# A change to a kernel

A Trainium2 kernel in Tile for eight cores. Each change is traced through the code before it is run; then its result is given, and at the end why.

## The inputs

The reference program's inputs, by name, type and shape, before any split over the cores:

~~~text
x: bfloat16 [1, 384, 384, 128]
L0_conv_norm_g: bfloat16 [128]
L0_conv_norm_b: bfloat16 [128]
L0_conv_Wl: bfloat16 [128, 128]
L0_conv_bl: bfloat16 [128]
L0_conv_Wlg: bfloat16 [128, 128]
L0_conv_blg: bfloat16 [128]
L0_conv_Wr: bfloat16 [128, 128]
L0_conv_br: bfloat16 [128]
L0_conv_Wrg: bfloat16 [128, 128]
L0_conv_brg: bfloat16 [128]
L0_conv_onorm_g: bfloat16 [128]
L0_conv_onorm_b: bfloat16 [128]
L0_conv_Wout: bfloat16 [128, 128]
L0_conv_bout: bfloat16 [128]
L0_conv_Wg: bfloat16 [128, 128]
L0_conv_bg: bfloat16 [128]
L1_conv_W_left: bfloat16 [128, 128]
L1_conv_b_left: bfloat16 [128]
L1_conv_W_right: bfloat16 [128, 128]
L1_conv_b_right: bfloat16 [128]
L1_conv_W_gate: bfloat16 [128, 128]
L1_conv_b_gate: bfloat16 [128]
L1_conv_W_eq: bfloat16 [128, 128]
L1_conv_b_eq: bfloat16 [128]
L1_conv_W_out: bfloat16 [128, 128]
L1_conv_b_out: bfloat16 [128]
L1_conv_ln_scale: bfloat16 [128]
L1_conv_ln_bias: bfloat16 [128]
~~~

## The kernel

This version passes the check below.

~~~python
import contextlib
from concourse import mybir
from concourse.kernels.custom_comms.operand import get_peer_info
from concourse.libnrt import PhysicalAddress, logical_to_physical_core_id
from concourse.masks import make_identity
BF = mybir.dt.bfloat16
F32 = mybir.dt.float32
I32 = mybir.dt.int32
ALU = mybir.AluOpType
ACT = mybir.ActivationFunctionType
GROUPS = [list(range(8))]
ENG = mybir.EngineType
ORDERED = {ENG.PE, ENG.Activation, ENG.DVE}
N = 384
C = 128
ROWS = 48
NB = 4
RB = 12
EPS = 1e-5
MAGIC = 0x5F3759DF
NZ = 6
def input_shard_spec():
    return {"x": (None, ("core_a", "core_b", "hbm"), None, None)}
def _pa(arm, rank):
    logical = arm.logical - arm.logical % 8 + rank
    return PhysicalAddress.from_phys(logical_to_physical_core_id(logical, arm.node_id_4), node_id=arm.node_id_4)
def _variance(E, pool, st, v, n, tag):
    d = pool.tile([128, n], F32, tag=tag + "d", name=tag + "d")
    m = pool.tile([128, n], F32, tag=tag + "m", name=tag + "m")
    return [
        lambda: E.tensor_tensor(d, st[:, :, 1], st[:, :, 4], ALU.subtract),
        lambda: E.scalar_tensor_tensor(m, st[:, :, 2], EPS * C, st[:, :, 5], ALU.add, ALU.add),
        lambda: E.scalar_tensor_tensor(d, d, 0.25, d, ALU.mult, ALU.mult),
        lambda: E.scalar_tensor_tensor(v, m, 1.0 / C, d, ALU.mult, ALU.add),
    ]
def _rsqrt(E, pool, v, rstd, n, tag):
    i = pool.tile([128, n], I32, tag=tag + "i", name=tag + "i")
    y = pool.tile([128, n], F32, tag=tag + "y", name=tag + "y")
    t = pool.tile([128, n], F32, tag=tag + "t", name=tag + "t")
    def newton(out):
        return [
            lambda: E.tensor_tensor(t, y, y, ALU.mult),
            lambda: E.scalar_tensor_tensor(t, t, -0.5, v, ALU.mult, ALU.mult),
            lambda: E.scalar_tensor_tensor(out, t, 1.5, y, ALU.add, ALU.mult),
        ]
    return [
        lambda: E.tensor_scalar(i, v.bitcast(I32), 1, None, ALU.logical_shift_right),
        lambda: E.tensor_scalar(y.bitcast(I32), i, -1, MAGIC, ALU.mult, ALU.add),
    ] + newton(y) + newton(rstd)
def _moments(E, pool, st, nm, rstd, n, tag):
    v = pool.tile([128, n], F32, tag=tag + "v", name=tag + "v")
    steps = _variance(E, pool, st, v, n, tag)
    return steps[:1] + [lambda: E.tensor_tensor(nm, st[:, :, 1], st[:, :, 4], ALU.add)] + steps[1:] + [
        lambda: E.tensor_scalar(nm, nm, -0.5, None, ALU.mult)] + _rsqrt(E, pool, v, rstd, n, tag)
def _weave(main, chain):
    main, chain = list(main), list(chain)
    n, done = len(main), 0
    for k, one in enumerate(main):
        one()
        upto = -(-len(chain) * (k + 1) // n)
        for step in chain[done:upto]:
            step()
        done = upto
    for step in chain[done:]:
        step()
def kernel(tc, ins, outs):
    nc = tc.nc
    x, out = ins["x"], outs[0]
    V, S, G, T = nc.vector, nc.scalar, nc.gpsimd, nc.tensor
    NP = ROWS // 2
    with contextlib.ExitStack() as es, contextlib.ExitStack() as es_p1:
        const = es.enter_context(tc.sbuf_pool(name="const", bufs=1))
        big = es.enter_context(tc.sbuf_pool(name="big", bufs=1))
        lrp = es.enter_context(tc.sbuf_pool(name="lrp", bufs=1))
        LB = 8 * 48 * RB * 2
        L = [lrp.tile([128, 8, 3, 16, RB], BF, name=f"L{b}", offset=b * LB) for b in range(NB)]
        Rr = big.tile([128, 48, 3, 8, NB, 4], BF, name="Rr")
        sx = const.tile([128, ROWS], F32, name="sx")
        p1 = es_p1.enter_context(tc.sbuf_pool(name="p1", bufs=2, reuse_waits="tile"))
        X = [p1.tile([128, 4, 3, 128], BF, name=f"X{k}", bufs=1) for k in range(ROWS // 4)]
        def xrow(r):
            return X[r // 4][:, r % 4]
        def load_x(k):
            nc.sync.dma_start(out=X[k].rearrange("p r s c -> p r (s c)"),
                              in_=x[0, 4 * k:4 * k + 4].rearrange("r (p s) c -> p r (s c)", s=3))
        load_x(0)
        ident = const.tile([128, 128], BF, name="ident")
        make_identity(nc, ident)
        ones = const.tile([128, 1], BF, name="ones")
        V.memset(ones, 1.0)
        Wcat = const.tile([128, 512], BF, name="Wcat")
        Wout = const.tile([128, 128], BF, name="Wout")
        Wg = const.tile([128, 128], BF, name="Wg")
        Wle = const.tile([128, 128], BF, name="Wle")
        Wgate = const.tile([128, 128], BF, name="Wgate")
        WrF = const.tile([128, 128], F32, name="WrF")
        WoC = const.tile([128, 128], BF, name="WoC")
        CC = const.tile([128, 128], BF, name="CC")
        lnsb = const.tile([128, 2, 128], BF, name="lnsb")
        vec = const.tile([128, 16], F32, name="vec")
        bo, bgx, ble, bgt, b384, bout1 = (vec[:, k:k + 1] for k in range(6))
        warm = const.tile([128, 1], BF, name="warm")
        S.activation(warm, ones, ACT.Sigmoid)
        groups = [(0, 2), (2, 4), (4, 8)] + [(8, 12)] + [(a, a + 6) for a in range(12, ROWS, 6)]
        gst = {}
        def group_of(r):
            return next(k for k, (a, e) in enumerate(groups) if a <= r < e)
        def stats_rows(rows):
            main, chain = [], []
            for r in rows:
                g = group_of(r)
                r0, r1 = groups[g]
                if g not in gst:
                    gst[g] = [p1.tile([128, 18] + k, F32, name=nme, bufs=4)
                              for nme, k in (("st", [6]), ("nm", []), ("rstd", []))]
                st, nm, rstd = gst[g]
                for s in range(3):
                    main.append(lambda o=st[:, (r - r0) * 3 + s], i=xrow(r)[:, s]: V.bn_stats(o, i))
                if r == r1 - 1:
                    nt = 3 * (r1 - r0)
                    chain += _moments(V, p1, st[:, 0:nt], nm[:, 0:nt], rstd[:, 0:nt], nt, f"a{nt}_")
            return main, chain
        for rows in (range(0, 2), range(2, 4)):
            main, chain = stats_rows(rows)
            if rows[0] == 0:
                _weave(main, [])
                first = chain
            else:
                _weave(main, first)
                first = chain
        with tc.sbuf_pool(name="prep", bufs=1) as pp, tc.psum_pool(name="prepp", bufs=1) as pps:
            vrow = pp.tile([2, 128], BF, name="vrow")
            raw = pp.tile([128, 4, 128], BF, name="raw")
            brow = pp.tile([1, 4, 128], BF, name="brow")
            for k, nme in enumerate(("norm_g", "norm_b")):
                nc.scalar.dma_start(out=vrow[k:k + 1, :], in_=ins["L0_conv_" + nme][None, :])
            for k, nme in enumerate(("Wl", "Wr", "Wlg", "Wrg")):
                (nc.sync if k % 2 else nc.scalar).dma_start(out=raw[:, k], in_=ins["L0_conv_" + nme][:, :])
            for k, nme in enumerate(("bl", "br", "blg", "brg")):
                (nc.sync if k % 2 else nc.scalar).dma_start(out=brow[:, k], in_=ins["L0_conv_" + nme][None, :])
            vps = pps.tile([128, 2], BF, name="vps")
            T.transpose(vps, vrow, ident[0:2, 0:2])
            vc = pp.tile([128, 2], F32, name="vc")
            V.tensor_copy(vc, vps)
            A0 = pp.tile([128, 128], BF, name="A0")
            G.affine_select(out=A0, in_=ident, pattern=[[0, 128]], compare_op=ALU.is_gt,
                            fill=-1.0, base=127, channel_multiplier=-1)
            M = pp.tile([128, 128], BF, name="M")
            V.tensor_scalar(M, A0, vc[:, 0:1], None, ALU.mult)
            V.tensor_copy(M[:, 127:128], vc[:, 1:2])
            e127 = pp.tile([1, 128], BF, name="e127")
            V.memset(e127, 0.0)
            V.memset(e127[:, 127:128], 1.0)
            wps = pps.tile([128, 512], F32, name="wps")
            T.matmul(wps, M, raw.rearrange("c g h -> c (g h)"), start=True, stop=False)
            T.matmul(wps, e127, brow.rearrange("c g h -> c (g h)"), start=False, stop=True)
            V.tensor_copy(Wcat, wps)
        for k in range(1, ROWS // 4):
            load_x(k)
        late = _late_loads(nc, p1, ins)
        with tc.psum_pool(name="ps1", bufs=2, reuse_waits="tile") as ps1:
            zbuf = [p1.tile([128, 6, 128], BF, name=f"z{k}", bufs=1) for k in range(NZ)]
            for zb in zbuf:
                G.memset(zb[:, :, 127:128], 1.0)
            last = {}
            def normalise(t):
                r = 2 * t
                g = group_of(r)
                st, nm, rstd = gst[g]
                z = zbuf[t % NZ]
                for k in range(6):
                    rr = r + k // 3
                    i = (rr - groups[g][0]) * 3 + k % 3
                    eng = V if t == 0 and k % 2 else G
                    inst = eng.tensor_scalar(z[:, k, 0:127], xrow(rr)[:, k % 3, 0:127],
                                             nm[:, i:i + 1], rstd[:, i:i + 1], ALU.add, ALU.mult)
                last[G] = inst
            zTs = {}
            def transpose(t):
                r = 2 * t
                z = zbuf[t % NZ]
                zfull = ps1.tile([128, 8, 128], BF, name="zps")
                zps = zfull[:, 0:6]
                sxp = zfull[:, 6:8].rearrange("p a b -> p (a b)").bitcast(F32)
                for k in range(6):
                    T.transpose(zps[:, k], z[:, k], ident)
                for k in range(6):
                    T.matmul(sxp[:, k // 3:k // 3 + 1], xrow(r + k // 3)[:, k % 3], ones,
                             start=(k % 3 == 0), stop=(k % 3 == 2))
                zTs[t] = p1.tile([128, 6, 128], BF, name="zT")
                S.copy(zTs[t], zps)
                S.copy(sx[:, r:r + 2], sxp[:, 0:2])
            def project(t, LRs):
                r = 2 * t
                todo = []
                def gated(o, a, g):
                    last[V] = V.tensor_tensor(o, a, g, ALU.mult)
                zT = zTs[t]
                for q in range(2):
                    rr = r + q
                    pos = (rr % RB % 3) * 4 + rr % RB // 3
                    pr = ps1.tile([128, 3, 512], F32, name="pr")
                    for k in range(3):
                        T.matmul(pr[:, k], zT[:, 3 * q + k], Wcat, start=True, stop=True)
                    sg = p1.tile([128, 3, 256], BF, name="sg")
                    last[S] = S.activation(sg, pr[:, :, 256:512], ACT.Sigmoid)
                    lin = pr[:, :, 0:256]
                    if q:
                        lin = p1.tile([128, 3, 256], BF, name="lin")
                        S.copy(lin, pr[:, :, 0:256])
                    todo.append(lambda o=LRs[:, :, :, :, :, pos].rearrange("p l d s h -> p s (l d) h"),
                                a=lin.rearrange("p s (m h) -> p s m h", h=16),
                                g=sg.rearrange("p s (m h) -> p s m h", h=16): gated(o, a, g))
                return todo
            def exchange(b, LRs):
                Rt = p1.tile([128, 8, 3, 16, RB], BF, name="Rt")
                with tc.collective(replica_groups=GROUPS, shared_outs=[Rt, L[b]], sems=2) as cc:
                    inc = [cc.remote_dma_broadcast_einops(
                        dst.rearrange("p e s h r -> p e (s h r)"),
                        LRs[:, k].rearrange("p e s h r -> p e (s h r)"),
                        remote_sem=cc.sems[k], rearrange="R p S f -> S p R f")
                        for k, dst in ((1, Rt), (0, L[b]))]
                    cc.wait_inc(cc.sems[1], inc[0], acquire=[Rt])
                    cc.wait_inc(cc.sems[0], inc[1], acquire=[L[b]])
                return Rt
            def reorder(b, Rt, late):
                for sp, E in enumerate((G, V, S)):
                    with tc.issue_after(last[E].ins) if late else contextlib.nullcontext():
                        (E.copy if E is S else E.tensor_copy)(
                            Rr[:, :, sp, :, b, :],
                            Rt[:, :, :, :, sp * 4:sp * 4 + 4].rearrange("p e s h u -> p (s h) e u"))
            LRs, Rts = {}, {}
            ahead, chain = 4, first
            with tc.manual_schedule(engines=ORDERED):
                normalise(0)
                for t in range(-2, NP):
                    if t >= 0 and t % 6 == 0:
                        LRs[t // 6] = p1.tile([128, 2, 8, 3, 16, RB], BF, name="LRs")
                    upto = min(ROWS, ahead + (4 if t < 0 else 2))
                    main, chain_next = stats_rows(range(ahead, upto))
                    ahead = upto
                    if t >= 0:
                        main += project(t, LRs[t // 6])
                    if 0 <= t + 1 < NP:
                        transpose(t + 1)
                    _weave(main, chain)
                    chain = chain_next
                    if 0 < t + 2 < NP:
                        normalise(t + 2)
                    if t >= 6 and t % 6 == 1:
                        Rts[t // 6 - 1] = exchange(t // 6 - 1, LRs[t // 6 - 1])
                    if t >= 6 and t % 6 == 5:
                        reorder(t // 6 - 1, Rts[t // 6 - 1], True)
                Rts[NB - 1] = exchange(NB - 1, LRs[NB - 1])
                _late_weights(nc, p1, ps1, late, ident, Wout, Wg, Wle, Wgate, WrF, WoC, CC, lnsb,
                              bo, bgx, ble, bgt, b384, bout1)
                reorder(NB - 1, Rts[NB - 1], False)
        es_p1.close()
        with tc.sbuf_pool(name="p2", bufs=2, reuse_waits="tile") as p2, \
                tc.psum_pool(name="ps2", bufs=1, reuse_waits="tile") as ps2:
            crs, css, stats, xrs, subs = {}, {}, {}, {}, {}
            P = [{} for _ in range(ROWS // 2)]
            def bank2():
                return ps2.tile([128, 2, 512], F32, name="mm", bufs=3)
            def einsum_group(b, i):
                if i == 0:
                    css[b] = p2.tile([128, 8, RB, 3, 16], BF, name="cs", bufs=1)
                sp, half = i // 2, i % 2
                ep = bank2()
                for hl in range(8):
                    h = half * 8 + hl
                    for s in range(3):
                        T.matmul(ep[:, hl // 4, hl % 4 * 96:hl % 4 * 96 + 96],
                                 Rr[:, s * 16 + h, sp].rearrange("p e b u -> p (e b u)"),
                                 L[b][:, :, s, h, :], start=(s == 0), stop=(s == 2))
                for c in range(2):
                    dst = css[b][:, :, :, sp, half * 8 + c * 4:half * 8 + c * 4 + 4].rearrange("p d r l -> p (d r) l")
                    src = ep[:, c, 0:384].rearrange("p (l f) -> p f l", l=4)
                    (V.tensor_copy if (b == 0 and c) else S.copy)(dst, src)
            def core_exchange(b):
                cs = css[b]
                cr = p2.tile([128, 8, RB, 3, 16], BF, name="cr", bufs=3)
                with tc.collective(replica_groups=GROUPS, shared_outs=[cr], sems=1) as cc:
                    inc = cc.remote_dma_broadcast_einops(
                        cr.rearrange("p d r s h -> p d (r s h)"),
                        cs.rearrange("p d r s h -> p d (r s h)"),
                        remote_sem=cc.sems[0], rearrange="R p S f -> S p R f")
                    cc.wait_inc(cc.sems[0], inc, acquire=[cr])
                crs[b] = cr
                stats[b] = (p2.tile([128, RB * 3, 6], F32, name="st2"),
                            p2.tile([128, RB * 3], F32, name="nm2"),
                            p2.tile([128, RB * 3], F32, name="rstd2"))
            dve, chains = [], []
            def core_stats(b, lo, hi):
                st, nm, rstd = stats[b]
                main = [lambda t=t: V.bn_stats(st[:, t], crs[b][:, :, t // 3, t % 3, :]) for t in range(lo, hi)]
                return main
            def core_moments(b, lo, hi):
                st, nm, rstd = stats[b]
                return _moments(V, p2, st[:, lo:hi], nm[:, lo:hi], rstd[:, lo:hi], hi - lo, "b")
            def where(t):
                k = t // 2
                return k // 3, k % 3, t % 2
            def load(k):
                b, sub = k // 3, k % 3
                xrs[k] = p2.tile([128, 4, 3, 128], BF, name="xr", bufs=3)
                i0 = RB * b + sub
                nc.sync.dma_start(out=xrs[k].rearrange("p r s c -> p r (s c)"),
                                  in_=x[0, i0:i0 + 10:3].rearrange("r (p s) c -> p r (s c)", s=3))
            def mm(W, rhs):
                ps = bank2()
                for q in range(2):
                    T.matmul(ps[:, q, 0:N], W, rhs[:, q], start=True, stop=True)
                return ps
            def stage_a(t):
                b, sub, rp = where(t)
                d = P[t]
                xps = ps2.tile([128, 2, 3, 128], BF, name="tp", bufs=2)
                for q in range(2):
                    for s in range(3):
                        T.transpose(xps[:, q, s], xrs[t // 2][:, rp * 2 + q, s], ident)
                d["xT"] = xT = p2.tile([128, 2, N], BF, name="xT", bufs=6)
                S.activation(xT, xps.rearrange("h q s p -> h q (s p)"), ACT.Identity, bias=bout1)
            def stage_g0(t):
                d = P[t]
                gp = mm(Wg, d["xT"])
                d["g"] = p2.tile([128, 2, N], BF, name="g_", bufs=5)
                S.activation(d["g"], gp[:, :, 0:N], ACT.Sigmoid, bias=bgx)
            def stage_n(t):
                b, sub, rp = where(t)
                st, nm, rstd = stats[b]
                P[t]["n"] = n_ = p2.tile([128, 2, 3, 128], BF, name="n_", bufs=3)
                for q in range(2):
                    pos = sub * 4 + rp * 2 + q
                    for s in range(3):
                        i = pos * 3 + s
                        G.tensor_scalar(n_[:, q, s].rearrange("p (e h) -> p e h", e=8), crs[b][:, :, pos, s, :],
                                        nm[:, i:i + 1], rstd[:, i:i + 1], ALU.add, ALU.mult)
            def stage_b(t):
                n_ = P[t]["n"]
                nps = ps2.tile([128, 2, 3, 128], BF, name="tp", bufs=2)
                for q in range(2):
                    for s in range(3):
                        T.transpose(nps[:, q, s], n_[:, q, s], ident)
                P[t]["nT"] = p2.tile([128, 2, N], BF, name="nT")
                S.copy(P[t]["nT"], nps.rearrange("h q s p -> h q (s p)"))
            def stage_c(t):
                d = P[t]
                zo = mm(Wout, d["nT"])
                d["sz"] = p2.tile([128, 2], F32, name="sz", bufs=3)
                d["zg"] = p2.tile([128, 2, N], BF, name="zg", bufs=7)
                for q in range(2):
                    dve.append(lambda q=q: V.scalar_tensor_tensor(
                        d["zg"][:, q], zo[:, q, 0:N], bo, d["g"][:, q], ALU.add, ALU.mult,
                        accum_out=d["sz"][:, q:q + 1]))
                d["x1"] = p2.tile([128, 2, N], BF, name="x1", bufs=7)
                dve.append(lambda: V.tensor_tensor(d["x1"], d["zg"], d["xT"], ALU.add))
            def stage_d(t):
                d = P[t]
                gt = mm(Wgate, d["x1"])
                gs = p2.tile([128, 2, N], BF, name="gs")
                S.activation(gs, gt[:, :, 0:N], ACT.Sigmoid, bias=bgt)
                le = mm(Wle, d["x1"])
                rsp = le[:, 1, N:N + 2]
                b, sub, rp = where(t)
                i0 = b * RB + sub + rp * 6
                T.matmul(rsp, WrF, sx[:, i0:i0 + 4:3], start=True, stop=False)
                T.matmul(rsp, WrF, d["sz"], start=False, stop=True)
                d["y"] = y = d["zg"]
                rs = p2.tile([128, 2], F32, name="rs")
                d["Wi"] = p2.tile([128, 2, 128], BF, name="Wi", bufs=5)
                dve.append(lambda: V.tensor_scalar(rs, rsp, b384, None, ALU.add))
                dve.append(lambda: V.scalar_tensor_tensor(y, le[:, :, 0:N], ble, gs, ALU.add, ALU.mult))
                for q in range(2):
                    dve.append(lambda q=q: V.tensor_scalar(d["Wi"][:, q], WoC, rs[:, q:q + 1], None, ALU.mult))
            def finals(t):
                d = P[t]
                fin = bank2()
                for q in range(2):
                    for s in range(3):
                        f = fin[:, q, s * 128:s * 128 + 128]
                        T.matmul(f, d["y"][:, q, s * 128:s * 128 + 128], d["Wi"][:, q], start=True, stop=False)
                        T.matmul(f, d["x1"][:, q, s * 128:s * 128 + 128], CC, start=False, stop=True)
                return fin
            def stage_e(t):
                k, rp = t // 2, t % 2
                if rp == 0:
                    subs[k] = (p2.tile([128, 6, 6], F32, name="st3"), p2.tile([128, 6], F32, name="sq"))
                st, sq = subs[k]
                fin = finals(t)
                for i in range(6):
                    f = fin[:, i // 3, i % 3 * 128:i % 3 * 128 + 128]
                    if rp == 0:
                        dve.append(lambda i=i, f=f: V.bn_stats(st[:, i], f))
                    else:
                        junk = p2.tile([128, 128], BF, name="junk")
                        S.activation(junk, f, ACT.Square, accum_out=sq[:, i:i + 1])
            def stage_f(k):
                st, sq = subs[k]
                v = p2.tile([128, 2, 6], F32, name="v3")
                rs3 = p2.tile([128, 12], F32, name="rs3")
                subs[k] = (rs3, p2.tile([128, 12, 128], BF, name="o", bufs=3))
                chains.extend(_variance(V, p2, st, v[:, 0], 6, "f"))
                chains.append(lambda: V.tensor_scalar(v[:, 1], sq, 1.0 / C, EPS, ALU.mult, ALU.add))
                chains.extend(_rsqrt(V, p2, v.rearrange("p a b -> p (a b)"), rs3, 12, "f"))
            def stage_g(t):
                rs3, o = subs[t // 2]
                rp = t % 2
                fin = finals(t)
                o = o[:, rp * 6:rp * 6 + 6]
                for q in range(2):
                    for s in range(3):
                        S.activation(o[:, q * 3 + s], fin[:, q, s * 128:s * 128 + 128], ACT.Copy,
                                     scale=rs3[:, rp * 6 + q * 3 + s:rp * 6 + q * 3 + s + 1])
                G.tensor_tensor(o, o, lnsb[:, 0:1].to_broadcast([128, 6, 128]), ALU.mult)
                G.tensor_tensor(o, o, lnsb[:, 1:2].to_broadcast([128, 6, 128]), ALU.add)
            def send(k):
                o = subs[k][1].rearrange("p (r s) c -> p r (s c)", s=3)
                b, sub = k // 3, k % 3
                if k % 2:
                    land = lrp.tile([128, 7, 4, N], BF, name=f"land{k}", offset=0)
                else:
                    land = p2.tile([128, 7, 4, N], BF, name="land", bufs=1)
                def rows(r):
                    i0 = ROWS * r + RB * b + sub
                    return out[0, i0:i0 + 10:3].rearrange("u (p s) c -> p u (s c)", s=3)
                with tc.collective(replica_groups=GROUPS, shared_outs=[land], sems=1, stream="land",
                                   alternate_barrier_sems=True) as cc:
                    for arm in tc.SwitchCoreId([mybir.EngineType.Pool, mybir.EngineType.SP], n=128):
                        me = arm.logical % 8
                        if me == 0:
                            cc.wait_entry_barrier(synchronizes=[land])
                            total = sum(bin(get_peer_info(_pa(arm, r), arm.pa).peer_dma_mask).count("1")
                                        for r in range(1, 8))
                            cc.wait_inc(cc.sems[0], total, acquire=[land])
                            nc.sync.dma_start(out=rows(0), in_=o)
                            for r in range(1, 8):
                                nc.sync.dma_start(out=rows(r), in_=land[:, r - 1])
                        else:
                            peer = get_peer_info(arm.pa, _pa(arm, 0))
                            cc.remote_dma(land[:, me - 1], o, remote_sem=cc.sems[0],
                                          pid=peer.peer_pid, routing_id=peer.peer_routing_id,
                                          dma_engine_mask=peer.peer_dma_mask)
            LEAD = 4
            load(0)
            load(1)
            load(2)
            with tc.manual_schedule(engines=ORDERED):
                for i in range(6):
                    einsum_group(0, i)
                core_exchange(0)
                stage_a(0)
                for t in range(LEAD):
                    stage_a(t + 1) if t + 1 < LEAD else None
                    stage_g0(t) if t + 1 < LEAD else None
                for i in range(6):
                    einsum_group(1, i)
                core_exchange(1)
                _weave(core_stats(0, 0, 12), [])
                _weave(core_stats(0, 12, 36), core_moments(0, 0, 12))
                _weave([], core_moments(0, 12, 36))
                stage_n(0)
                for t in range(NP + 8):
                    nb, i = t // 6 + 1, t % 6
                    if nb < NB and i:
                        lo, hi = ((0, 0), (0, 9), (9, 18), (18, 27), (27, 36), (36, 36))[i]
                        dve.extend(core_stats(nb, lo, hi))
                        if i == 5:
                            chains.extend(core_moments(nb, 0, 36))
                    if 1 <= t < NP + 1:
                        stage_c(t - 1)
                    if 3 <= t < NP + 3:
                        stage_d(t - 3)
                    if t < NP:
                        stage_b(t)
                    if t + LEAD - 1 < NP:
                        stage_g0(t + LEAD - 1)
                    if t + LEAD < NP:
                        stage_a(t + LEAD)
                        if t % 2 == 1 and (t + LEAD) // 2 + 1 < 12:
                            load((t + LEAD) // 2 + 1)
                    if 7 <= t < NP + 7:
                        stage_g(t - 7)
                    if 4 <= t < NP + 4:
                        stage_e(t - 4)
                    if t >= 6 and t % 2 == 0 and t // 2 - 3 < 12:
                        stage_f(t // 2 - 3)
                    if t < 6:
                        einsum_group(2 + t // 3, t % 3 * 2)
                        einsum_group(2 + t // 3, t % 3 * 2 + 1)
                    _weave(dve, chains)
                    dve.clear()
                    chains.clear()
                    if t + 1 < NP:
                        stage_n(t + 1)
                    if t == 3:
                        core_exchange(2)
                    if t == 6:
                        core_exchange(3)
                    if t >= 9 and t % 2 == 1:
                        send((t - 9) // 2)
def _late_loads(nc, pp, ins):
    cols = ("L0_conv_onorm_g", "L0_conv_onorm_b", "L0_conv_bout", "L0_conv_bg", "L1_conv_b_left",
            "L1_conv_b_right", "L1_conv_b_gate", "L1_conv_b_eq", "L1_conv_b_out")
    vrow = pp.tile([9, 128], BF, name="vrow2", bufs=1)
    for k, nme in enumerate(cols):
        nc.sync.dma_start(out=vrow[k:k + 1, :], in_=ins[nme][None, :])
    w5 = pp.tile([128, 7, 128], BF, name="w5", bufs=1)
    for k, nme in enumerate(("L0_conv_Wout", "L0_conv_Wg", "L1_conv_W_left", "L1_conv_W_eq",
                             "L1_conv_W_gate", "L1_conv_W_out", "L1_conv_W_right")):
        nc.sync.dma_start(out=w5[:, k], in_=ins[nme][:, :])
    lnrow = pp.tile([1, 2, 128], BF, name="lnrow", bufs=1)
    nc.sync.dma_start(out=lnrow[:, 0], in_=ins["L1_conv_ln_scale"][None, :])
    nc.sync.dma_start(out=lnrow[:, 1], in_=ins["L1_conv_ln_bias"][None, :])
    return vrow, w5, lnrow
def _late_weights(nc, pp, pps, late, ident, Wout, Wg, Wle, Wgate, WrF, WoC, CC, lnsb,
                  bo, bgx, ble, bgt, b384, bout1):
    V, T = nc.vector, nc.tensor
    vrow, w5, lnrow = late
    psb = pps.tile([128, 8, 128], BF, name="zps").rearrange("p a b -> p (a b)")
    ps = psb.bitcast(F32)
    T.transpose(psb[:, 0:9], vrow, ident[0:9, 0:9])
    vb = pp.tile([128, 9], BF, name="vb")
    V.tensor_copy(vb, psb[:, 0:9])
    vc = pp.tile([128, 9], F32, name="vc2")
    V.tensor_copy(vc, vb)
    og, ob, bout0, bg0, bl1, br1, bgate1, beq1, bo1 = (vc[:, k:k + 1] for k in range(9))
    onesr = pp.tile([1, 128], BF, name="onesr")
    V.memset(onesr, 1.0)
    T.matmul(ps[:, 256:512], onesr, lnrow.rearrange("a b c -> a (b c)"), start=True, stop=True)
    V.tensor_copy(lnsb, ps[:, 256:512].rearrange("p (b c) -> p b c", b=2))
    V.tensor_scalar(Wout, w5[:, 0], og, None, ALU.mult)
    V.tensor_copy(Wg, w5[:, 1])
    V.tensor_tensor(Wle, w5[:, 2], w5[:, 3], ALU.add)
    V.tensor_copy(Wgate, w5[:, 4])
    V.tensor_copy(WrF, w5[:, 6])
    for k, (W, j) in enumerate(((w5[:, 0], 1), (Wg, 8), (Wle, 8), (Wgate, 8))):
        T.matmul(ps[:, 64 + k:65 + k], W, vb[:, j:j + 1], start=True, stop=True)
    V.tensor_tensor(bo, ps[:, 64:65], bout0, ALU.add)
    V.tensor_tensor(bgx, bg0, ps[:, 65:66], ALU.subtract)
    V.tensor_tensor(ble, bl1, beq1, ALU.add)
    V.tensor_tensor(ble, ble, ps[:, 66:67], ALU.subtract)
    V.tensor_tensor(bgt, bgate1, ps[:, 67:68], ALU.subtract)
    V.tensor_scalar(b384, br1, float(N), None, ALU.mult)
    V.tensor_copy(bout1, bo1)
    V.tensor_scalar(CC, ident, -1.0 / C, None, ALU.add)
    woT = pp.tile([128, 128], BF, name="woT")
    T.transpose(psb[:, 0:128], w5[:, 5], ident)
    V.tensor_copy(woT, psb[:, 0:128])
    T.matmul(ps[:, 128:256], woT, CC, start=True, stop=True)
    V.tensor_copy(WoC, ps[:, 128:256])
~~~

## The check

Each version is built for the chip and then run in the instruction-level simulator with its race detector on. The run must end, and the outputs must be finite and agree with the reference within bounds. A version can fail by a data race, a semaphore race, a deadlock, NaN or inf, wrong values, a read of memory that it has not written, or a refusal by the build. The simulator fills memory that was never written with NaN and refuses most reads of bytes that still belong to an earlier tile. Tile gives a tile its slot at its first write; tiles of one tag take their slots in the order in which the code first writes them, while other ready work may be reordered; a deadlock over slots is found when the kernel is built.

## Change 1, to the kernel above

~~~diff
--- before.py
+++ after.py
@@ -10,7 +10,7 @@
 ACT = mybir.ActivationFunctionType
 GROUPS = [list(range(8))]
 ENG = mybir.EngineType
-ORDERED = {ENG.PE, ENG.Activation, ENG.DVE}
+ORDERED = {ENG.PE, ENG.Activation, ENG.DVE, ENG.Pool}
 N = 384
 C = 128
 ROWS = 48
@@ -63,6 +63,12 @@
         done = upto
     for step in chain[done:]:
         step()
+class _Opened:
+    def __init__(self, manager):
+        self.manager = manager
+        self.cc = manager.__enter__()
+    def close(self):
+        self.manager.__exit__(None, None, None)
 def kernel(tc, ins, outs):
     nc = tc.nc
     x, out = ins["x"], outs[0]
@@ -162,7 +168,6 @@
             zbuf = [p1.tile([128, 6, 128], BF, name=f"z{k}", bufs=1) for k in range(NZ)]
             for zb in zbuf:
                 G.memset(zb[:, :, 127:128], 1.0)
-            last = {}
             def normalise(t):
                 r = 2 * t
                 g = group_of(r)
@@ -172,9 +177,8 @@
                     rr = r + k // 3
                     i = (rr - groups[g][0]) * 3 + k % 3
                     eng = V if t == 0 and k % 2 else G
-                    inst = eng.tensor_scalar(z[:, k, 0:127], xrow(rr)[:, k % 3, 0:127],
-                                             nm[:, i:i + 1], rstd[:, i:i + 1], ALU.add, ALU.mult)
-                last[G] = inst
+                    eng.tensor_scalar(z[:, k, 0:127], xrow(rr)[:, k % 3, 0:127],
+                                      nm[:, i:i + 1], rstd[:, i:i + 1], ALU.add, ALU.mult)
             zTs = {}
             def transpose(t):
                 r = 2 * t
@@ -191,44 +195,48 @@
                 S.copy(zTs[t], zps)
                 S.copy(sx[:, r:r + 2], sxp[:, 0:2])
             def project(t, LRs):
+                todo = []
                 r = 2 * t
-                todo = []
+                def place(rr):
+                    return (rr % RB % 3) * 4 + rr % RB // 3
                 def gated(o, a, g):
-                    last[V] = V.tensor_tensor(o, a, g, ALU.mult)
-                zT = zTs[t]
-                for q in range(2):
-                    rr = r + q
-                    pos = (rr % RB % 3) * 4 + rr % RB // 3
-                    pr = ps1.tile([128, 3, 512], F32, name="pr")
-                    for k in range(3):
-                        T.matmul(pr[:, k], zT[:, 3 * q + k], Wcat, start=True, stop=True)
-                    sg = p1.tile([128, 3, 256], BF, name="sg")
-                    last[S] = S.activation(sg, pr[:, :, 256:512], ACT.Sigmoid)
+                    V.tensor_tensor(o, a, g, ALU.mult)
+                swap = place(r) > place(r + 1)
+                p0, p1_ = sorted((place(r), place(r + 1)))
+                for s in range(3):
+                    pr = ps1.tile([128, 2, 512], F32, name="pr", bufs=3)
+                    for q in range(2):
+                        T.matmul(pr[:, q], zTs[t][:, 3 * (q ^ swap) + s], Wcat, start=True, stop=True)
+                    sg = p1.tile([128, 2, 256], BF, name="sg", bufs=4)
+                    S.activation(sg, pr[:, :, 256:512], ACT.Sigmoid)
                     lin = pr[:, :, 0:256]
-                    if q:
-                        lin = p1.tile([128, 3, 256], BF, name="lin")
+                    if s == 2 or (s == 1 and t % 2):
+                        lin = p1.tile([128, 2, 256], BF, name="lin", bufs=3)
                         S.copy(lin, pr[:, :, 0:256])
-                    todo.append(lambda o=LRs[:, :, :, :, :, pos].rearrange("p l d s h -> p s (l d) h"),
+                    todo.append(lambda o=LRs[:, :, :, s, :, p0:p1_ + 1:p1_ - p0].rearrange("p l d h r -> p r (l d) h"),
                                 a=lin.rearrange("p s (m h) -> p s m h", h=16),
                                 g=sg.rearrange("p s (m h) -> p s m h", h=16): gated(o, a, g))
                 return todo
-            def exchange(b, LRs):
+            def announce(b):
                 Rt = p1.tile([128, 8, 3, 16, RB], BF, name="Rt")
-                with tc.collective(replica_groups=GROUPS, shared_outs=[Rt, L[b]], sems=2) as cc:
-                    inc = [cc.remote_dma_broadcast_einops(
-                        dst.rearrange("p e s h r -> p e (s h r)"),
-                        LRs[:, k].rearrange("p e s h r -> p e (s h r)"),
-                        remote_sem=cc.sems[k], rearrange="R p S f -> S p R f")
-                        for k, dst in ((1, Rt), (0, L[b]))]
-                    cc.wait_inc(cc.sems[1], inc[0], acquire=[Rt])
-                    cc.wait_inc(cc.sems[0], inc[1], acquire=[L[b]])
+                return Rt, _Opened(tc.collective(replica_groups=GROUPS, shared_outs=[Rt, L[b]], sems=2))
+            def exchange(b, LRs, opened):
+                Rt, op = opened
+                cc = op.cc
+                inc = [cc.remote_dma_broadcast_einops(
+                    dst.rearrange("p e s h r -> p e (s h r)"),
+                    LRs[:, k].rearrange("p e s h r -> p e (s h r)"),
+                    remote_sem=cc.sems[k], rearrange="R p S f -> S p R f")
+                    for k, dst in ((1, Rt), (0, L[b]))]
+                cc.wait_inc(cc.sems[1], inc[0], acquire=[Rt])
+                cc.wait_inc(cc.sems[0], inc[1], acquire=[L[b]])
+                op.close()
                 return Rt
-            def reorder(b, Rt, late):
+            def reorder(b, Rt):
                 for sp, E in enumerate((G, V, S)):
-                    with tc.issue_after(last[E].ins) if late else contextlib.nullcontext():
-                        (E.copy if E is S else E.tensor_copy)(
-                            Rr[:, :, sp, :, b, :],
-                            Rt[:, :, :, :, sp * 4:sp * 4 + 4].rearrange("p e s h u -> p (s h) e u"))
+                    (E.copy if E is S else E.tensor_copy)(
+                        Rr[:, :, sp, :, b, :],
+                        Rt[:, :, :, :, sp * 4:sp * 4 + 4].rearrange("p e s h u -> p (s h) e u"))
             LRs, Rts = {}, {}
             ahead, chain = 4, first
             with tc.manual_schedule(engines=ORDERED):
@@ -236,7 +244,7 @@
                 for t in range(-2, NP):
                     if t >= 0 and t % 6 == 0:
                         LRs[t // 6] = p1.tile([128, 2, 8, 3, 16, RB], BF, name="LRs")
-                    upto = min(ROWS, ahead + (4 if t < 0 else 2))
+                    upto = min(ROWS, ahead + (4 if t < 1 else 2))
                     main, chain_next = stats_rows(range(ahead, upto))
                     ahead = upto
                     if t >= 0:
@@ -247,14 +255,16 @@
                     chain = chain_next
                     if 0 < t + 2 < NP:
                         normalise(t + 2)
-                    if t >= 6 and t % 6 == 1:
-                        Rts[t // 6 - 1] = exchange(t // 6 - 1, LRs[t // 6 - 1])
-                    if t >= 6 and t % 6 == 5:
-                        reorder(t // 6 - 1, Rts[t // 6 - 1], True)
-                Rts[NB - 1] = exchange(NB - 1, LRs[NB - 1])
+                    if t >= 0 and t % 6 == 3:
+                        opened = announce(t // 6)
+                    if t >= 6 and t % 6 == 0:
+                        Rts[t // 6 - 1] = exchange(t // 6 - 1, LRs[t // 6 - 1], opened)
+                    if t >= 6 and t % 6 == 4:
+                        reorder(t // 6 - 1, Rts[t // 6 - 1])
+                Rts[NB - 1] = exchange(NB - 1, LRs[NB - 1], opened)
                 _late_weights(nc, p1, ps1, late, ident, Wout, Wg, Wle, Wgate, WrF, WoC, CC, lnsb,
                               bo, bgx, ble, bgt, b384, bout1)
-                reorder(NB - 1, Rts[NB - 1], False)
+                reorder(NB - 1, Rts[NB - 1])
         es_p1.close()
         with tc.sbuf_pool(name="p2", bufs=2, reuse_waits="tile") as p2, \
                 tc.psum_pool(name="ps2", bufs=1, reuse_waits="tile") as ps2:
@@ -277,16 +287,17 @@
                     dst = css[b][:, :, :, sp, half * 8 + c * 4:half * 8 + c * 4 + 4].rearrange("p d r l -> p (d r) l")
                     src = ep[:, c, 0:384].rearrange("p (l f) -> p f l", l=4)
                     (V.tensor_copy if (b == 0 and c) else S.copy)(dst, src)
-            def core_exchange(b):
-                cs = css[b]
-                cr = p2.tile([128, 8, RB, 3, 16], BF, name="cr", bufs=3)
-                with tc.collective(replica_groups=GROUPS, shared_outs=[cr], sems=1) as cc:
-                    inc = cc.remote_dma_broadcast_einops(
-                        cr.rearrange("p d r s h -> p d (r s h)"),
-                        cs.rearrange("p d r s h -> p d (r s h)"),
-                        remote_sem=cc.sems[0], rearrange="R p S f -> S p R f")
-                    cc.wait_inc(cc.sems[0], inc, acquire=[cr])
-                crs[b] = cr
+            def core_announce(b):
+                crs[b] = p2.tile([128, 8, RB, 3, 16], BF, name="cr", bufs=3)
+                return _Opened(tc.collective(replica_groups=GROUPS, shared_outs=[crs[b]], sems=1))
+            def core_exchange(b, op):
+                cs, cr, cc = css[b], crs[b], op.cc
+                inc = cc.remote_dma_broadcast_einops(
+                    cr.rearrange("p d r s h -> p d (r s h)"),
+                    cs.rearrange("p d r s h -> p d (r s h)"),
+                    remote_sem=cc.sems[0], rearrange="R p S f -> S p R f")
+                cc.wait_inc(cc.sems[0], inc, acquire=[cr])
+                op.close()
                 stats[b] = (p2.tile([128, RB * 3, 6], F32, name="st2"),
                             p2.tile([128, RB * 3], F32, name="nm2"),
                             p2.tile([128, RB * 3], F32, name="rstd2"))
@@ -414,59 +425,67 @@
                                      scale=rs3[:, rp * 6 + q * 3 + s:rp * 6 + q * 3 + s + 1])
                 G.tensor_tensor(o, o, lnsb[:, 0:1].to_broadcast([128, 6, 128]), ALU.mult)
                 G.tensor_tensor(o, o, lnsb[:, 1:2].to_broadcast([128, 6, 128]), ALU.add)
-            def send(k):
-                o = subs[k][1].rearrange("p (r s) c -> p r (s c)", s=3)
-                b, sub = k // 3, k % 3
+            def land_announce(k):
                 if k % 2:
                     land = lrp.tile([128, 7, 4, N], BF, name=f"land{k}", offset=0)
                 else:
                     land = p2.tile([128, 7, 4, N], BF, name="land", bufs=1)
+                return land, _Opened(tc.collective(replica_groups=GROUPS, shared_outs=[land], sems=1, stream="land",
+                                                   alternate_barrier_sems=True))
+            def send(k, opened):
+                o = subs[k][1].rearrange("p (r s) c -> p r (s c)", s=3)
+                b, sub = k // 3, k % 3
+                land, op = opened
+                cc = op.cc
                 def rows(r):
                     i0 = ROWS * r + RB * b + sub
                     return out[0, i0:i0 + 10:3].rearrange("u (p s) c -> p u (s c)", s=3)
-                with tc.collective(replica_groups=GROUPS, shared_outs=[land], sems=1, stream="land",
-                                   alternate_barrier_sems=True) as cc:
-                    for arm in tc.SwitchCoreId([mybir.EngineType.Pool, mybir.EngineType.SP], n=128):
-                        me = arm.logical % 8
-                        if me == 0:
-                            cc.wait_entry_barrier(synchronizes=[land])
-                            total = sum(bin(get_peer_info(_pa(arm, r), arm.pa).peer_dma_mask).count("1")
-                                        for r in range(1, 8))
-                            cc.wait_inc(cc.sems[0], total, acquire=[land])
-                            nc.sync.dma_start(out=rows(0), in_=o)
-                            for r in range(1, 8):
-                                nc.sync.dma_start(out=rows(r), in_=land[:, r - 1])
-                        else:
-                            peer = get_peer_info(arm.pa, _pa(arm, 0))
-                            cc.remote_dma(land[:, me - 1], o, remote_sem=cc.sems[0],
-                                          pid=peer.peer_pid, routing_id=peer.peer_routing_id,
-                                          dma_engine_mask=peer.peer_dma_mask)
+                for arm in tc.SwitchCoreId([ENG.Pool, ENG.SP], n=128):
+                    me = arm.logical % 8
+                    if me == 0:
+                        cc.wait_entry_barrier(synchronizes=[land])
+                        total = sum(bin(get_peer_info(_pa(arm, r), arm.pa).peer_dma_mask).count("1")
+                                    for r in range(1, 8))
+                        cc.wait_inc(cc.sems[0], total, acquire=[land])
+                        nc.sync.dma_start(out=rows(0), in_=o)
+                        for r in range(1, 8):
+                            nc.sync.dma_start(out=rows(r), in_=land[:, r - 1])
+                    else:
+                        peer = get_peer_info(arm.pa, _pa(arm, 0))
+                        cc.remote_dma(land[:, me - 1], o, remote_sem=cc.sems[0],
+                                      pid=peer.peer_pid, routing_id=peer.peer_routing_id,
+                                      dma_engine_mask=peer.peer_dma_mask)
+                op.close()
             LEAD = 4
             load(0)
             load(1)
             load(2)
             with tc.manual_schedule(engines=ORDERED):
+                op = core_announce(0)
                 for i in range(6):
                     einsum_group(0, i)
-                core_exchange(0)
-                stage_a(0)
+                core_exchange(0, op)
+                op = core_announce(1)
                 for t in range(LEAD):
-                    stage_a(t + 1) if t + 1 < LEAD else None
-                    stage_g0(t) if t + 1 < LEAD else None
+                    stage_a(t)
+                    if t:
+                        stage_g0(t - 1)
                 for i in range(6):
                     einsum_group(1, i)
-                core_exchange(1)
+                core_exchange(1, op)
                 _weave(core_stats(0, 0, 12), [])
-                _weave(core_stats(0, 12, 36), core_moments(0, 0, 12))
-                _weave([], core_moments(0, 12, 36))
+                _weave(core_stats(0, 12, 24), core_moments(0, 0, 12))
                 stage_n(0)
+                dve.extend(core_stats(0, 24, 36))
+                chains.extend(core_moments(0, 12, 36))
                 for t in range(NP + 8):
                     nb, i = t // 6 + 1, t % 6
-                    if nb < NB and i:
-                        lo, hi = ((0, 0), (0, 9), (9, 18), (18, 27), (27, 36), (36, 36))[i]
-                        dve.extend(core_stats(nb, lo, hi))
-                        if i == 5:
-                            chains.extend(core_moments(nb, 0, 36))
+                    if nb < NB and i < 4:
+                        dve.extend(core_stats(nb, i * 9, i * 9 + 9))
+                    if nb < NB and i == 4:
+                        chains.extend(core_moments(nb, 0, 36))
+                    if t >= 8 and t % 2 == 0:
+                        opened = land_announce((t - 8) // 2)
                     if 1 <= t < NP + 1:
                         stage_c(t - 1)
                     if 3 <= t < NP + 3:
@@ -485,20 +504,20 @@
                         stage_e(t - 4)
                     if t >= 6 and t % 2 == 0 and t // 2 - 3 < 12:
                         stage_f(t // 2 - 3)
-                    if t < 6:
-                        einsum_group(2 + t // 3, t % 3 * 2)
-                        einsum_group(2 + t // 3, t % 3 * 2 + 1)
+                    for i in range((t - 1) * 2, (t - 1) * 2 + 2):
+                        if 0 <= i < 12:
+                            einsum_group(2 + i // 6, i % 6)
                     _weave(dve, chains)
                     dve.clear()
                     chains.clear()
                     if t + 1 < NP:
                         stage_n(t + 1)
-                    if t == 3:
-                        core_exchange(2)
-                    if t == 6:
-                        core_exchange(3)
+                    if t in (2, 5):
+                        op = core_announce(t // 3 + 2)
+                    if t in (4, 7):
+                        core_exchange(t // 3 + 1, op)
                     if t >= 9 and t % 2 == 1:
-                        send((t - 9) // 2)
+                        send((t - 9) // 2, opened)
 def _late_loads(nc, pp, ins):
     cols = ("L0_conv_onorm_g", "L0_conv_onorm_b", "L0_conv_bout", "L0_conv_bg", "L1_conv_b_left",
             "L1_conv_b_right", "L1_conv_b_gate", "L1_conv_b_eq", "L1_conv_b_out")
~~~

### Trace

1. The hunks, in order.
   - `ORDERED` gains `ENG.Pool`, so Pool keeps code order in both manual schedules.
   - `_Opened` enters a collective early and closes it by `close()`.
   - `last` and `issue_after` go from `normalise`, `project` and `reorder`.
   - `project` loops over s instead of q; `pr` becomes [128,2,512] F32 with bufs=3, `sg` bufs=4, `lin` bufs=3. LRs is written at two positions by a stepped slice.
   - `exchange` is split into `announce` (t%6==3) and `exchange` (t%6==0); `reorder` moves to t%6==4; the stats lookahead becomes 4 rows at t=0 too.
   - Phase 2: `core_exchange` and `send` are split likewise; stats of block 0 move in part into the main loop; block stats run in 9s for i=0..3, moments at i=4; einsum groups shift one trip; exchanges move to t=4 and 7.

2. PSUM in phase 1. `pr` is 2×512×4 = 4096 bytes, two banks, three slots: 6 banks. `zps` is 8×128×2 = 2048 bytes, one bank, two slots: 2. The sum is 8. Each `T.matmul(pr[:, q], ...)` fills one bank of 512 fp32, with its own start, as the Trainium skill's PSUM page limits it.

3. Does `project` place rows rightly? For t=0, place(0)=0 and place(1)=4, so the slice is 0:5:4. For t=1, place(2)=8 and place(3)=1: swap is True, the slice is 1:9:7, giving 1 and 8, and q=0 takes zT index 3*1+s, which is row 3. For t=4, row 8 has 10 and row 9 has 3; the slice 3:11:7 gives 3 and 10, again swapped. For t=23, place(46)=7 and place(47)=11: 7:12:4. The output reads p, r, (l d), h of sizes 2, 16, 16, and a, g have the same. The placement agrees with the earlier code.

4. Can the slots of `sg`, `lin`, `pr` jam? One trip needs three `sg` (of 4), three `pr` (of 3), at most two `lin` (of 3). The gating multiplies are run by `_weave` in the same trip, ahead of the next trip's `project`, so each slot has a DVE reader in front of the next writer. No cycle there.

5. Does each `normalise` find its moments with the new lookahead? t=-2 takes rows 4–7 and weaves the chain of (2,4); t=-1 takes 8–11 and weaves (4,8); t=0 takes 12–15 and weaves (8,12); t=1 takes 16–17; t=2 weaves (12,18). `normalise(1)` at t=-1 reads rows 2–3, `normalise(2)` at t=0 rows 4–5, `normalise(4)` at t=2 rows 8–9, `normalise(6)` at t=4 rows 12–13. Each chain is already emitted. Rows end at 48 at t=16, well ahead of `normalise(23)` at t=21. Here a chain goes with the following trip's main, since `chain = chain_next` comes after the weave.

6. Collectives of phase 1. announce(0) t=3, exchange(0) t=6, announce(1) t=9, ..., announce(3) t=21, the last exchange after the loop: never two open. LRs[0] is full after t=5. Rt[2], announced at t=15, takes the slot of Rt[0], read by `reorder` at t=10. LRs[2] at t=12 takes that of LRs[0], sent at t=6. Could ordered Pool wait in a circle? At t=6 Pool has emitted `normalise(8)`; the exchange needs gated writes of t≤5, which do not depend on later Pool work. The engine that carries the barrier signals is not in the printed lines.

7. Exchanges of phase 2. Einsum i runs 0,1 at t=1, up to 4,5 at t=3 for b=2, and 6..11 at t=4..6 for b=3. `core_exchange(t // 3 + 1)` gives 2 at t=4 and 3 at t=7; the announcements give 2 at t=2 and 3 at t=5. `cs` has bufs=1, and css[3] is first written at t=4 by ACT, ahead in code of `core_exchange(2)`. Does that jam? Pool reaches that send after `stage_n(5)`, which needs block-0 moments and the `n_` slot freed by `stage_b(2)`, none of which lies behind ACT's css[3] copy. ACT merely waits for the send. crs[3] takes the slot of crs[0], last read by `stage_n(5)` at the end of t=4, and is announced at t=5.

8. Land tiles. announce k at t=8+2k, send k at t=9+2k, up to k=11 at t=30 and 31; no overlap with the exchange of t=7. land1 occupies 7×4×384×2 = 21504 bytes over L[0], L[1] and part of L[2] (9216 bytes each); the last einsum is at t=6, land1 is announced at t=10.

9. Block-0 statistics. Formerly `_weave(core_stats(0, 12, 36), core_moments(0, 0, 12))` was followed by `_weave([], core_moments(0, 12, 36))`, so every bn_stats preceded the chain over 12..36. Now 0..12 is emitted, then 12..24 with the chain of 0..12, and then `dve.extend(core_stats(0, 24, 36))` and `chains.extend(core_moments(0, 12, 36))`. Both lists go to one `_weave(dve, chains)` at t=0. Is the chain held until the stats are finished?

10. Run that weave. At t=0, nb=1 and i=0, so `core_stats(1, 0, 9)` adds 9; stage_c, stage_d, stage_e and stage_f are not reached. main has 12+9 = 21 entries. The chain has 4 variance steps, 2 for nm and 8 for rsqrt, 14 in all. After main[0], `upto = -(-len(chain) * (k + 1) // n)` is ceil(14/21) = 1. Chain step 0 runs then: `E.tensor_tensor(d, st[:, :, 1], st[:, :, 4], ALU.subtract)` with st = st2[:, 12:36]. Only st2 0..24 have been written; entries 25..35 are not. Step 1 (the nm sum) runs after main[1], and step 2 (reading entries 2 and 5) after main[3], with 28..35 still unwritten.

11. Could another line have written those bytes? stats[0] is made in `core_exchange(0)`, the first `st2` tile; the sole writer is `V.bn_stats(st[:, t], ...)`, one entry each. Could the schedule delay the chain? DVE is in ORDERED, so it keeps the code order, and dependency tracking would see the later bn_stats as writes after the read. The read therefore precedes the writes on every schedule. p2 opens after `es_p1.close()`, so the bytes are either an earlier p1 tile's or untouched.

12. Other moments: for blocks 1–3, stats end at i=3 and the chain is emitted at i=4, a separate weave. `stage_n(0)` reads indices 0..5 and `stage_n(1)` 6..11, both covered by the chain of 0..12. The premature read is confined to block 0's 12..36.

13. Weighing: no certain cycle appears in the collectives, and space and shapes close. The premature read of st2 entries 25..35 is certain, on the first trip of the phase-2 loop. The forecast is that the run stops on a read of unwritten or foreign bytes.

Verdict before the run: it reads memory that it has not written, or goes out of bounds (chance of passing: 3 in 100).

### Result

The version read memory that it had not written, or went out of bounds.

~~~text
concourse.bass_interp.WorkerFailure: Worker process crashed during simulation: 2 (exit code 1), 3 (exit code 1), 4 (exit code 1), 7 (exit code 1), 8 (exit code 1)
Worker 2 raised RuntimeError: Attempt to read data for sbuf tensor st2_1900 (id: 292) accessed memory that's potentially conflicting with
- z2_264 (line 168, id: 67)
(The other workers' errors are in this exception's `raised`, and on stderr.)
~~~

## Trying a fix

Step 10 found this fault: `st2_1900` in worker 2's message is its tile `st2`, whose bytes still belonged to phase 1's `z2_264`. The repair must emit the 12..36 chain after trip 0's weave, yet before `stage_n(2)`; trip 1's weave is that place.

~~~diff
--- before.py
+++ after.py
@@ -478,9 +478,10 @@
                 stage_n(0)
                 dve.extend(core_stats(0, 24, 36))
-                chains.extend(core_moments(0, 12, 36))
                 for t in range(NP + 8):
                     nb, i = t // 6 + 1, t % 6
                     if nb < NB and i < 4:
                         dve.extend(core_stats(nb, i * 9, i * 9 + 9))
+                    if t == 1:
+                        chains.extend(core_moments(0, 12, 36))
                     if nb < NB and i == 4:
                         chains.extend(core_moments(nb, 0, 36))
~~~

Trip 0 now weaves 21 bn_stats with no chain; trip 1 weaves the 14 chain steps among 12 main entries, and `stage_n(2)`, first to use index 12, follows. No tile is added, and the tags keep their order. The crash came in phase 2, so phase 1 is largely exercised; the split collectives and the landing tiles of phase 2 remain the risk of a hidden second fault. Chance of passing: 82 in 100.

The patched version passed the check.

The run confirms the cure in the simulator; the patched version was not run on a chip. Each chain step over 12..36 now follows all the writes of its slice, so the program itself changes. Given up is the overlap of that chain with block 0's last `bn_stats` in trip 0. "trip 1's weave is that place" is too narrow: `_weave([], core_moments(0, 12, 36))` right after trip 0's weave would also do by the code, untested. The "must" of "The repair must emit the 12..36 chain after trip 0's weave" is too strict as well: weaving the `bn_stats` of 24..36 and then the chain over 12..36 ahead of the loop would also put each read after its writes, untested.

## Why change 1 failed

`_weave` spreads its chain among main by count alone, without regard to data; the rule comes from its code, and the check refuses the early read. Before the change, `_weave(core_stats(0, 12, 36), core_moments(0, 0, 12))` came wholly before `_weave([], core_moments(0, 12, 36))`. By the code's order a chip would also compute the moments of block 0's entries 25..35 from stale bytes; not run.

The trace in hindsight. The forecast was right, and steps 9 to 11 decided it. One sentence of step 4 is too broad: where `S.copy` fills `lin`, the last reader of that `pr` slot is ACT and not a DVE multiply, but the reader still comes before the next trip's writer. The result settles the either/or of steps 11 and 13: the bytes were an earlier `p1` tile's and not NaN-filled untouched memory. Step 6 left the barrier signals' engine open as not printed; the patched version keeps those collective lines and ended its run, which covers the simulator only. The run of the patched version showed no second fault.

To carry over. When a change hands a consumer chain to the same interleaving call as the writes it reads, compute after which entry of `main` each chain step is emitted and compare it with the last write of the whole slice that it reads. Here the fix was to leave the chain for the following trip's weave.
